# A change to a kernel

A Trainium2 kernel in raw Bass. Each change is traced through the code before it is run; then its result is given, and at the end why.

## The inputs

From the reference program:

~~~python
kernel_name = 'mk_metaformer_d2_conv_nhwc768_r2_d189d4'
~~~

The reference program's inputs, by name, type and shape:

~~~text
x: float32 [1, 32, 32, 384]
L0_conv_qkv_w: float32 [384, 1152]
L0_conv_qkv_b: float32 [1152]
L0_conv_proj_w: float32 [384, 384]
L0_conv_proj_b: float32 [384]
L0_conv_rel_pos_h: float32 [63, 32]
L0_conv_rel_pos_w: float32 [63, 32]
L0_ffn_Wr: float32 [384, 8]
L0_ffn_br: float32 [8]
L0_ffn_Wgu: float32 [8, 384, 768]
L0_ffn_bgu: float32 [8, 768]
L0_ffn_Wd: float32 [8, 384, 384]
L0_ffn_bd: float32 [8, 384]
L1_conv_w_qkv: float32 [640, 384]
L1_conv_w_out: float32 [384, 384]
L1_ffn_Wg_s: float32 [1, 384, 768]
L1_ffn_Wu_s: float32 [1, 384, 768]
L1_ffn_Wd_s: float32 [1, 768, 384]
L1_ffn_Wg_r: float32 [8, 384, 768]
L1_ffn_Wu_r: float32 [8, 384, 768]
L1_ffn_Wd_r: float32 [8, 768, 384]
L1_ffn_W_router: float32 [384, 8]
L1_ffn_expert_bias: float32 [8]
~~~

## The kernel

This version passes the check below. Parts that the changes do not touch are left out, as marked.

~~~python
from contextlib import ExitStack
import concourse.bass as bass
from concourse import mybir
F32 = mybir.dt.float32
F32R = mybir.dt.float32r
I32 = mybir.dt.int32
U32 = mybir.dt.uint32
ACT = mybir.ActivationFunctionType
ALU = mybir.AluOpType
AX = mybir.AxisListType
P = 128
GRID = 32
T = GRID * GRID
NT = T // P
C = 384
KC = C // P
D = 32
G = P // D
QK_SCALE = D ** -0.5
REL_SCALE = D ** 0.5
BANK = 512
HALF = T // BANK
WIN = 7
# ... lines 24 to 29 left out
class Steps:
    def __init__(self, eng, sem):
        self.eng, self.sem, self.n, self.off = eng, sem, 0, None
# ... lines 33 to 38 left out
    def enter(self, turn, per_turn):
        self.first, self.per = self.n, per_turn
        self.off = turn * per_turn
    def leave(self, turns):
        assert self.n - self.first == self.per
        self.off = None
        self.n = self.first + self.per * turns
class Moe:
    def __init__(self, layer, inner, slots):
        self.layer, self.I, self.slots = layer, inner, slots
# ... lines 49 to 51 left out
def build(nc, x, qkv_w, qk_b, v_b, proj_w, proj_b, rel_both, Wr0, br0, Wgu0, bgu0, Wd0, bd0,
          w_qkv1, w_out1, Wg_s, Wu_s, Wd_s, Wg_r, Wu_r, Wd_r, Wr1, br1, out):
    ctx = ExitStack()
    base = [nc.sbuf_base + (-nc.sbuf_base) % 64]
    top = [0]
    def sb(name, shape, dt=F32):
# ... lines 58 to 60 left out
        t = nc.alloc_sbuf_tensor_at(name, shape, dt, offset=base[0])
        base[0] += size + (-size) % 64
        top[0] = max(top[0], base[0])
        return t
    moes = [Moe(0, 384, 4), Moe(1, 768, 2)]
    with ctx:
        def sem(name):
            return ctx.enter_context(nc.semaphore(name))
        X = sb("X", [P, NT, C])
        lane = base[0]
        Xn = sb("Xn", [P, NT, C])
        expS = nc.alloc_sbuf_tensor_at("expS", [P, 4, 2 * BANK], F32, offset=lane)
        k_part0 = nc.alloc_sbuf_tensor_at("k_part0", [P, 2, 2, T], F32R, offset=lane)
        base[0] = lane + 4 * 4 * 2 * BANK
        XnT = sb("XnT", [P, KC, T])
        ident = sb("ident", [P, P])
        before = sb("before", [P, P])
        ones = sb("ones", [P, P])
# ... lines 79 to 85 left out
        mask_const = nc.alloc_sbuf_tensor_at("mask_const", [P, T], F32, offset=base[0])
# ... lines 87 to 111 left out
        shared_base = base[0]
# ... lines 113 to 115 left out
        relh_bd = sb("relh_bd", [P, REL, G])
        relw_bd = sb("relw_bd", [P, REL, G])
        rel_t = sb("rel_t", [P, 2, REL])
        rel_diff = nc.alloc_sbuf_tensor_at("rel_diff", [P, GRID, GRID, G], F32, offset=base[0])
        V = sb("V", [P, NT, C])
        sum_exp = sb("sum_exp", [P, BANK])
        weighted_exp = sb("weighted_exp", [P, BANK])
        nmax = sb("nmax", [P, KC, G * NT])
        nmax_part = sb("nmax_part", [P, 2, G, NT // HALF])
        attT = XnT
        arena = base[0]
        STACK = 4 * G * T
        def at(name, shape, offset, dt=F32):
            size = 4
            for n in shape[1:]:
                size *= n
            assert arena + offset + size <= nc.sbuf_usable_end, (name, arena + offset + size, nc.sbuf_usable_end)
            return nc.alloc_sbuf_tensor_at(name, shape, dt, offset=arena + offset)
        Q_HI, Q_LO, RH_HI, RH_LO, RW_HI, RW_LO = range(6)
        parts0 = at("parts0", [P, KC, 6, T], 0, F32R)
        PARTS = 4 * KC * 6 * T
        QA = [[at("QA00", [P, G, T], PARTS, F32R), at("QA01", [P, G, T], 0, F32R)]]
        KS = [[at("KS00", [P, G, T], PARTS + STACK, F32R), at("KS01", [P, G, T], STACK, F32R)]]
        QB = [[at("QB00", [P, G, T], PARTS + 2 * STACK, F32R), at("QB01", [P, G, T], 2 * STACK, F32R)]]
        zero_src = at("zero_src", [P, C], PARTS)
        q32 = at("q32", [P, KC, T], PARTS + 2 * STACK)
# ... lines 142 to 147 stand in the diff
        gated = [at("gated0", [P, 2, 768], 73728)]
        pre = at("pre", [P, 2, 768], 79872)
        hid = [at("hid0", [P, 2, 384], 86016)]
        hidT = [at("hidT0", [P, 2, 3, P], 89088)]
        ks1 = at("KS10", [P, G, T], 92160, F32R)
        KS.append([ks1, ks1])
        QA.append([at("QA10", [P, G, T], 108544, F32R), at("QA11", [P, G, T], STACK, F32R)])
        QB.append([at("QB10", [P, G, T], 0, F32R), at("QB11", [P, G, T], 2 * STACK, F32R)])
        q_part1 = at("q_part1", [P, KC, 2, T], 3 * STACK, F32R)
        k_part1 = at("k_part1", [P, 2, T], 73728, F32R)
        Wqkv.append(at("Wqkv1", [P, KC, C + 2 * P], 124928))
        Wproj.append(at("Wproj1", [P, KC, C], 128000))
        I1 = moes[1].I
        Wgu.append(at("Wgu1", [P, 2, KC, 2 * I1], 0))
        Wd.append(at("Wd1", [P, 2, I1 // P, C], 36864))
        shared_gu = at("shared_gu", [P, KC, 2 * I1], 55296)
        shared_d = at("shared_d", [P, I1 // P, C], 73728)
        gated.append(at("gated1", [P, 2, I1], 82944))
        hid.append(at("hid1", [P, 2, I1], 89088))
        hidT.append(at("hidT1", [P, 2, I1 // P, P], 95232))
        shared_hidT = at("shared_hidT", [P, I1 // P, T], 82944)
        shared_gate = at("shared_gate", [P, 2, BANK], 107520)
        xn_hi = at("xn_hi", [P, KC, T], 111616, F32R)
        slot_gu, slot_d = 4 * KC * 2 * I1, 4 * (I1 // P) * C
        gu_hi = at("gu_hi", [P, KC, 2 * I1], slot_gu, F32R)
        gu_lo = at("gu_lo", [P, KC, 2 * I1], 2 * (slot_gu + slot_d), F32R)
        assert 2 * 4 * T <= slot_d
        xn_lo = [at(f"xn_lo{kc}", [P, T], 2 * slot_gu + slot_d + 4 * T * kc, F32R) for kc in range(2)]
        xn_lo.append(at("xn_lo2", [P, T], 123904, F32R))
        base[0] = shared_base
# ... lines 178 to 181 left out
        assert base[0] <= arena, (base[0], arena)
        PS = ctx.enter_context(nc.psum_tensor("PS", [P, 8, BANK], F32))
# ... lines 184 to 216 left out
        parts_stored = sem("parts_stored")
# ... lines 218 to 222 left out
        v_biased = sem("v_biased")
        max_psum = sem("max_psum")
        max_done = sem("max_done")
        max_merged = sem("max_merged")
        nmax_psum = sem("nmax_psum")
        nmax_act = sem("nmax_act")
# ... lines 229 to 235 stand in the diff
        proj_dve = sem("proj_dve")
        xs_zeroed = sem("xs_zeroed")
        zero_ready = sem("zero_ready")
        logits_psum = sem("logits_psum")
        logits_act = sem("logits_act")
        route_psum = sem("route_psum")
# ... lines 242 to 279 left out
        PARTS_STORED = KC - 1
        K_DMAS = 2 * G
        def placed(dmas, layer, c):
            return 16 * sum(dmas[la][ch] for la in range(2) for ch in range(KC)
                            if (la, ch) <= (layer, c) and ch % 2 == c % 2)
        JOBS = [2 * KC * HALF + 16, (KC + 1) * HALF]
        def jobs(layer):
            if layer == 0:
                first = [("q", c, half) for half in range(HALF) for c in range(KC)]
                rel = [("relh", n, 0) for n in range(8)] + [("relw", n, 0) for n in range(8)]
                k = [("k", c, half) for c in range(KC) for half in range(HALF)]
                every = first + k[:HALF] + rel + k[HALF:]
# ... lines 292 to 297 left out
        LATE_JOBS = JOBS[0] - 2 * HALF
# ... lines 299 to 309 left out
        def units(layer):
            out = []
            for half in range(HALF):
                for kt in range(NT):
                    lo, hi = (0, NT - 1) if layer == 0 else (kt - 1, kt + 1)
                    lo, hi = max(lo, 4 * half), min(hi, 4 * half + 3)
                    if lo <= hi:
                        out.append((half, kt, (lo - 4 * half) * P, (hi + 1 - 4 * half) * P))
# ... lines 318 to 322 left out
            return parts0[:, :, RW_LO if lo else RW_HI, :].rearrange("p c (n r) -> p c r n", r=GRID)[:, :, 4 * a:4 * a + 4, :], src
        U = [len(units(0)), len(units(1))]
        PV_BEFORE = [0, KC * U[0]]
        TILES = G * NT // HALF
        BLOCKS = KC * HALF
        def pieces(hb):
            return TILES * HALF if 0 < hb < BLOCKS else TILES
# ... lines 330 to 335 stand in the diff
            return (0, T) if layer == 0 else (max(qt - 1, 0) * P, min(qt + 2, NT) * P)
# ... lines 337 to 342 stand in the diff
            if hb % BLOCKS == 0:
                return i, 0, T, 2 * (i % 3)
            if hb < BLOCKS:
                return i // HALF, i % HALF * BANK, (i % HALF + 1) * BANK, 4 + i % 2
            return i, 0, T, 4 + i % 2
        FIRST, TURNS = 2, (ROUTED_BLOCKS - 2 - 3) // 4
        LAST = FIRST + 4 * TURNS
# ... lines 350 to 364 left out
        def _(sp):
# ... lines 366 to 371 left out
            for g in range(G):
# ... lines 373 to 387 left out
            def place_heads(dst, rows, c, kind, done):
                order = "(g p) t -> p g t" if kind == "qk" else "(p g) t -> p g t"
                place(dst, rows.rearrange(order, g=G), done)
            def place_direct(dst, src, kind, done):
                for g in range(G):
                    rows = src[D * g:D * g + D] if kind == "qk" else src[g:P:G]
                    place(dst[:, g, :], rows.bitcast(F32), done)
            def place_same(dst, rows, done):
                place(dst, rows.rearrange("p (a t) -> p a t", a=1).broadcast_to([rows.shape[0], G, T]), done)
# ... lines 397 to 414 left out
            def store_parts(c):
                sp.dma_start(part_rows[c].rearrange("n p t -> p n t"), parts0[:, c].bitcast(F32)).then_inc(parts_stored, 16)
# ... lines 417 to 435 left out
            sp.dma_start(key_rows[0][0:1, :].rearrange("p (a n) -> p a n", n=P),
                         ones[D:D + 1, :].rearrange("p (a n) -> p a n", a=1).broadcast_to([1, T // P, P])).then_inc(const_stored, 16)
# ... lines 438 to 468 left out
            sp.wait_ge(parts_stored, 16 * PARTS_STORED)
# ... lines 470 to 474 left out
            sp.wait_ge(score_psum, 2 * U[0])
# ... lines 476 to 500 left out
            sp.wait_ge(score_psum, 2 * (PV_BEFORE[1] + U[1]))
# ... lines 502 to 511 left out
        def _(pool):
            st = Steps(pool, pool_step)
            st.wait(pool.memset(ident[:, :], 0.0))
            st.wait(pool.affine_select(out=ident[:, :], in_=ident[:, :], compare_op=ALU.not_equal, fill=1.0,
                                       base=0, pattern=[[-1, P]], channel_multiplier=1))
# ... lines 517 to 520 left out
            pool.wait_ge(rel_in, 16 * G)
            for g in range(G):
                rows = slice(D * g, D * g + D)
                st.wait(pool.tensor_scalar(relh_bd[rows, :, g], rel_t[rows, 0, :], REL_SCALE, None, ALU.mult))
                st.wait(pool.tensor_scalar(relw_bd[rows, :, g], rel_t[rows, 1, :], REL_SCALE, None, ALU.mult))
            window = bass.AP(relh_bd, 0, [[relh_bd[:, :, :].ap[0][0], P], [G, GRID], [G, GRID], [1, G]])
            first = relh_bd[:, 0:GRID, :].rearrange("p i (a g) -> p i a g", a=1).broadcast_to([P, GRID, GRID, G])
            st.wait(pool.tensor_tensor(rel_diff[:, :, :, :], window, first, ALU.subtract))
            pool.sem_inc(rel_ready, 1)
            st.wait(pool.memset(ones[:, :], 1.0))
            st.wait(pool.affine_select(out=before[:, :], in_=ones[:, :], compare_op=ALU.is_gt, fill=0.0,
                                       base=0, pattern=[[1, P]], channel_multiplier=-1))
            st.wait(pool.iota(iota_e[:, :], pattern=[[1, E]], base=0, channel_multiplier=0,
                              allow_small_or_imprecise_dtypes=True))
            st.wait(pool.iota(iota_blk[:, :], pattern=[[1, 32]], base=0, channel_multiplier=0,
                              allow_small_or_imprecise_dtypes=True))
            st.wait(pool.iota(thresholds[:, :], pattern=[[P, 8]], base=0, channel_multiplier=0,
# ... lines 538 to 542 left out
            st.wait(pool.affine_select(out=kc[D:2 * D], in_=kc[D:2 * D], compare_op=ALU.not_equal, fill=1.0,
                                       base=-(GRID - 1), pattern=[[1, GRID], [0, GRID]], channel_multiplier=1))
            st.wait(pool.affine_select(out=kc[2 * D:3 * D], in_=kc[2 * D:3 * D], compare_op=ALU.not_equal, fill=1.0,
                                       base=-(GRID - 1), pattern=[[0, GRID], [1, GRID]], channel_multiplier=1))
# ... lines 547 to 549 left out
            for lo, hi, start, slope in ((0, 3, 0, 0), (3, 28, 0, 1), (28, 32, 25, 0)):
                n = hi - lo
                for rows, by_row in ((slice(D, 2 * D), True), (slice(2 * D, 3 * D), False)):
                    view = mc[rows, lo:hi, :] if by_row else mc[rows, :, lo:hi]
                    pat = (lambda s: [[s, n], [0, GRID]]) if by_row else (lambda s: [[0, GRID], [s, n]])
                    st.wait(pool.affine_select(out=view, in_=view, compare_op=ALU.is_ge, fill=MASKED,
                                               base=GRID - 1 - start, pattern=pat(-slope), channel_multiplier=-1))
                    st.wait(pool.affine_select(out=view, in_=view, compare_op=ALU.is_ge, fill=MASKED,
                                               base=start + WIN - 1 - (GRID - 1), pattern=pat(slope),
                                               channel_multiplier=1))
            pool.sem_inc(pool_const, 1)
            for layer in range(2):
                if layer == 0:
                    pool.wait_ge(bias_in, 16 * 2)
                    pool.wait_ge(xn_ready, NT)
                    pool.tensor_tensor(X[:, :, :], X[:, :, :],
                                       p_bias[:, :].rearrange("p (a c) -> p a c", a=1).broadcast_to([P, NT, C]),
                                       ALU.add).then_inc(x_biased, 1)
                    for t in range(NT):
                        pool.wait_ge(v_copied, t + 1)
                        pool.tensor_tensor(V[:, t, :], V[:, t, :], v_bias[:, :], ALU.add).then_inc(v_biased, 1)
                if layer:
                    pool.wait_ge(job_dve, job_number(1, "k", 0))
# ... lines 573 to 588 stand in the diff
                        pool.dma_start(dst_gu[:, :, n * width:(n + 1) * width],
                                       src.rearrange("(k p) n -> p k n", p=P)).then_inc(done, 16)
                    pool.dma_start(dst_d, down.rearrange("(k p) n -> p k n", p=P)).then_inc(done, 16)
                def expert(e, slot):
                    one = lambda w: w[bass.ds(e, 1)].rearrange("a k n -> (a k) n")
                    gate_up, down = ([Wg_r, Wu_r], Wd_r) if layer else ([Wgu0], Wd0)
                    load_weights([one(w) for w in gate_up], one(down), Wgu[layer][:, slot], Wd[layer][:, slot], w_in)
# ... lines 596 to 618 left out
                for q in range(early, m.slots):
                    pool.wait_ge(w_in, W_BEFORE[layer] + q * W_LOAD[layer])
                    pool.wait_ge(shared_psum, HALF * m.IC)
# ... lines 622 to 638 left out
        def _(act):
            def ln_and_transposes(n):
                def root(half):
                    act.wait_ge(var_ready, 2 * n + half + 1)
                    tiles = slice(NT // 2 * half, NT // 2 * (half + 1))
                    act.activation(std[:, tiles], var_eps[:, tiles], ACT.Sqrt).then_inc(std_ready, 1)
                def copy(half, kc):
                    act.wait_ge(xT_psum, 6 * n + 3 * half + kc + 1)
                    act.activation(XnT[:, kc, half * BANK:(half + 1) * BANK], PS[:, 3 * half + kc, :],
                                   ACT.Copy).then_inc(xT_act, 1)
# ... lines 649 to 656 left out
            for layer in range(2):
# ... lines 658 to 660 left out
                for n, (kind, a, b) in enumerate(jobs(layer)):
                    act.wait_ge(job_psum, JOBS[0] * layer + n + 1)
                    bank = job_bank(layer, n)
                    cols = slice(b * BANK, (b + 1) * BANK)
                    if kind == "q":
# ... lines 666 to 669 left out
                        else:
                            act.activation(q_part(1, a, False)[:, cols], PS[:, bank, :], ACT.Copy).then_inc(hi_act, 1)
                        continue
                    if kind == "k":
# ... lines 674 to 678 left out
                        else:
                            act.activation(k_part(1, a, False)[:, cols], PS[:, bank, :], ACT.Copy).then_inc(hi_act, 1)
                        continue
                    dst, src = rel_views(kind, False, a, bank)
                    act.activation(dst, src, ACT.Copy).then_inc(hi_act, 1)
                base = PV_BEFORE[layer]
                def copy_rows(c, half, pair):
                    hb = BLOCKS * layer + HALF * c + half
                    if pair == 0:
                        act.wait_ge(nmax_psum, hb + 1)
                        act.wait_ge(b_in[c % 2], placed(B_DMAS, layer, c))
                    rows = 1 if layer == 0 else D
                    for g in (2 * pair, 2 * pair + 1):
# ... lines 692 to 713 stand in the diff
                if layer == 0:
                    act.wait_ge(k_stored, 16 * 2)
                per_half = U[layer] // HALF
                for c in range(KC):
                    for unit, (half, kt, lo, hi) in enumerate(units(layer)):
# ... lines 719 to 730 stand in the diff
                    act.wait_ge(shared_in, 16 * 3)
                    for f in chunks:
                        act.activation(chunk_of(gu_hi, f), chunk_of(shared_gu, f), ACT.Copy).then_inc(gu_hi_ready, 1)
                if layer:
                    round_weights(range(1))
                for half in range(HALF):
                    cols = slice(half * BANK, (half + 1) * BANK)
                    if layer:
                        if half:
                            act.wait_ge(xT_dve, 2 * (2 * layer + 2))
                        for kc in range(KC):
                            act.wait_ge(xT_act, 4 * (2 * layer + 1) + 3 + half)
                            act.activation(xn_hi[:, kc, cols], XnT[:, kc, cols], ACT.Copy).then_inc(xn_hi_ready, 1)
# ... lines 744 to 753 left out
                if layer:
                    for n in range(HALF * m.IC):
# ... lines 756 to 759 left out
                act.activation(warm[:, :], ones[:, 0:1], ACT.Silu if layer else ACT.Sigmoid)
                def copy_xT(b, par):
# ... lines 762 to 764 left out
                    act.activation(xbT[:, par].rearrange("p k n -> p (k n)"), PS[:, 6, 0:C], ACT.Copy).then_inc(bT_act, 1)
# ... lines 766 to 776 left out
                def copy_hT(b, par):
# ... lines 778 to 780 left out
                    act.activation(hidT[layer][:, par, 0:3].rearrange("p k n -> p (k n)"),
                                   PS[:, 3 * par, 0:3 * P], ACT.Copy).then_inc(hT_copied, 1)
# ... lines 783 to 794 left out
        def _(dve):
            st = Steps(dve, dve_step)
            def normalise(n, half, eps):
                tiles = range(NT // 2 * half, NT // 2 * (half + 1))
                ts = slice(tiles[0], tiles[-1] + 1)
                for t in tiles:
                    last = dve.bn_aggr(mv[:, t, :], stats[:, t, :])
                st.wait(last)
                dve.tensor_scalar(var_eps[:, ts], mv[:, ts, 1], eps, None, ALU.add).then_inc(var_ready, 1)
                dve.wait_ge(std_ready, 2 * n + half + 1)
                st.wait(dve.reciprocal(rstd[:, ts], std[:, ts]))
                for t in tiles:
                    dve.tensor_scalar(Xn[:, t, :], X[:, t, :], mv[:, t, 0:1], rstd[:, t:t + 1],
                                      ALU.subtract, ALU.mult).then_inc(xn_ready, 1)
            def copy_transposes(n):
                for kc in (1, 2):
                    dve.wait_ge(xT_psum, 6 * n + 3 + kc + 1)
                    dve.tensor_copy(XnT[:, kc, BANK:2 * BANK], PS[:, 3 + kc, :]).then_inc(xT_dve, 1)
# ... lines 813 to 817 left out
            for layer in range(2):
                if layer == 0:
                    for t in range(NT):
                        statistics(t, x_in[t // 2], 16)
                        if t % (NT // 2) == NT // 2 - 1:
                            normalise(0, t // (NT // 2), 1e-6)
# ... lines 824 to 826 left out
                for n, (kind, a, b) in enumerate(jobs(layer)):
                    bank = job_bank(layer, n)
                    cols = slice(b * BANK, (b + 1) * BANK)
                    dve.wait_ge(hi_act, JOBS[0] * layer + n + 1)
                    if kind in ("q", "k"):
# ... lines 832 to 834 left out
                        dve.scalar_tensor_tensor(part(layer, a, True)[:, cols], PS[:, bank, :], bias,
                                                 part(layer, a, False)[:, cols].bitcast(F32), ALU.add,
                                                 ALU.subtract).then_inc(job_dve, 1)
                    else:
                        dst, src = rel_views(kind, True, a, bank)
                        hi, _ = rel_views(kind, False, a, bank)
                        dve.tensor_tensor(dst, src, hi.bitcast(F32), ALU.subtract).then_inc(job_dve, 1)
                def maxima(hb, some):
                    for i in some:
                        j, k0, k1, bank = piece_place(hb, i)
                        c, g, qt = tile_of(hb, j)
                        lo, hi = keys_of(layer, qt)
# ... lines 847 to 849 left out
                        elif layer == 0:
                            src, dst = PS[:, bank, :], nmax_part[:, i % HALF, g, qt % (NT // HALF):qt % (NT // HALF) + 1]
                        else:
                            src, dst = PS[:, bank, 0:hi - lo], nmax[:, c, NT * g + qt:NT * g + qt + 1]
                        dve.tensor_reduce(dst, src, axis=AX.XY if hb == 0 else AX.X,
                                          op=ALU.max, negate=True).then_inc(max_done, 1)
                def merge(hb):
                    c, half = hb // HALF % KC, hb % HALF
                    dst = nmax[:, c, :].rearrange("p (g h n) -> p g h n", g=G, h=HALF)[:, :, half, :]
# ... lines 859 to 872 stand in the diff
                                merge(hb + 1)
                        if v == ROWS_AT[layer] and hb > first_block:
                            reciprocals(hb - 1, 1)
                reciprocals(end_block - 1, TAIL_CUTS)
                m = moes[layer]
                for t in range(NT):
# ... lines 879 to 881 left out
                    dve.tensor_tensor(X[:, t, :], X[:, t, :], PS[:, t, 0:C], ALU.add).then_inc(proj_dve, 1)
                    statistics(t, proj_dve, NT * layer + t + 1)
                    if t % (NT // 2) == NT // 2 - 1:
                        normalise(2 * layer + 1, t // (NT // 2), 1e-5)
                copy_transposes(2 * layer + 1)
                if layer:
                    for half in range(HALF):
                        cols = slice(half * BANK, (half + 1) * BANK)
# ... lines 890 to 909 left out
                dve.tensor_tensor(picked[:, :, :], chosen[:, 0], chosen[:, 1], ALU.add).then_inc(picked_ready, 1)
                dve.wait_ge(exp_gap, layer + 1)
                st.wait(dve.tensor_scalar(weight[:, 0, :], weight[:, 1, :], 1.0, None, ALU.add))
                st.wait(dve.reciprocal(weight[:, 0, :], weight[:, 0, :]))
                st.wait(dve.tensor_tensor(weight[:, 1, :], weight[:, 1, :], weight[:, 0, :], ALU.mult))
# ... lines 915 to 918 left out
                for r, shift in enumerate((1, 2, 4)):
                    src, dst = tile_cum[r], tile_cum[r + 1]
                    dve.tensor_copy(dst[:, 0:shift], src[:, 0:shift])
                    st.wait(dve.tensor_tensor(dst[:, shift:], src[:, shift:], src[:, :NT - shift], ALU.add))
                st.wait(dve.tensor_tensor(over[:, :, :], tile_cum[3][:, NT - 1, :].rearrange("p (e a) -> p e a", a=1).broadcast_to([P, E, 8]),
                                          thresholds[:, :].rearrange("p (a k) -> p a k", a=1).broadcast_to([P, E, 8]), ALU.is_gt))
                st.wait(dve.tensor_reduce(blk_cum[0][:, :], over[:, :, :], axis=AX.X, op=ALU.add))
                for r, shift in enumerate((1, 2, 4)):
                    src, dst = blk_cum[r], blk_cum[r + 1]
                    dve.tensor_copy(dst[:, 0:shift], src[:, 0:shift])
                    st.wait(dve.tensor_tensor(dst[:, shift:], src[:, shift:], src[:, :E - shift], ALU.add))
                st.wait(dve.tensor_tensor(start_row[:, :], blk_cum[3][:, :], blk_cum[0][:, :], ALU.subtract))
                st.wait(dve.tensor_scalar(start_row[:, :], start_row[:, :], float(P), None, ALU.mult))
                st.wait(dve.tensor_tensor(place[:, :, :], tile_cum[3][:, :, :], tile_cum[0][:, :, :], ALU.subtract))
                st.wait(dve.tensor_tensor(place[:, :, :], place[:, :, :], rank, ALU.add))
                st.wait(dve.tensor_tensor(place[:, :, :], place[:, :, :],
                                          start_row[:, :].rearrange("p (a e) -> p a e", a=1).broadcast_to([P, NT, E]), ALU.add))
                for k in range(TOP):
                    last = dve.tensor_tensor(place_k[:, k], place[:, :, :], chosen[:, k], ALU.mult)
                st.wait(last)
                st.wait(dve.tensor_reduce(row_f[:, :, :], place_k[:, :, :, :], axis=AX.X, op=ALU.add))
# ... lines 940 to 943 left out
                st.wait(dve.tensor_reduce(ord_f[:, 0:nr], blk_ge[:, 0:nr], axis=AX.X, op=ALU.add))
# ... lines 945 to 949 left out
                if layer:
                    for n in range(HALF * m.IC):
                        half, f = n // m.IC, n % m.IC
                        dve.wait_ge(shared_silu, n + 1)
                        dve.tensor_tensor(shared_hidT[:, f, half * BANK:(half + 1) * BANK], shared_gate[:, n % 2, :],
                                          PS[:, 2 * (n % 3) + 1, :], ALU.mult).then_inc(shared_hid, 1)
                    for t in range(NT):
                        dve.wait_ge(shared_y, t + 1)
                        dve.tensor_tensor(X[:, t, :], X[:, t, :], PS[:, 3 + t % 3, 0:C], ALU.add).then_inc(shared_added, 1)
# ... lines 959 to 964 left out
                def hidden(b, par):
                    I = m.I
                    if layer:
# ... lines 968 to 970 left out
                        dve.tensor_tensor(hid[layer][:, par, 0:I], gated[layer][:, par, 0:I], flat(3 * par, 3)[:, I:2 * I],
                                          ALU.mult).then_inc(hid_done, 1)
# ... lines 973 to 977 left out
                    st.wait(dve.tensor_tensor(pre[:, par, 0:2 * I], flat(3 * par, 2)[:, 0:2 * I],
                                              bgu[:, bass.ds(s, 1), :].rearrange("p a n -> p (a n)"), ALU.add))
# ... lines 980 to 984 left out
                    st.wait(dve.tensor_tensor(gated[layer][:, par, I:2 * I], gated[layer][:, par, 0:I], pre[:, par, 0:I], ALU.mult))
                    dve.scalar_tensor_tensor(hid[layer][:, par, 0:I], pre[:, par, I:2 * I], 1.0, gated[layer][:, par, I:2 * I],
                                             ALU.add, ALU.mult).then_inc(hid_done, 1)
                def stored_before(b, par):
                    return b * 8 + (layer * 16 * ((m.blocks + 1 - par) // 2) - 8 * par)
                def copy_y(b, par):
# ... lines 991 to 997 left out
                    else:
                        dve.tensor_tensor(yb[:, par, :], PS[:, 7, 0:C],
                                          bd[:, bass.ds(q % m.slots, 1), :].rearrange("p a n -> p (a n)"), ALU.add).then_inc(y_dve, 1)
# ... lines 1001 to 1021 left out
                for t in range(NT):
                    dve.wait_ge(got_in[t % 4], 64 * layer + 32 * (t // 4 + 1))
                    st.wait(dve.scalar_tensor_tensor(X[:, t, :], got[:, t % 4, 0, :], weight[:, 0, t:t + 1], X[:, t, :],
                                                     ALU.mult, ALU.add))
                    dve.scalar_tensor_tensor(X[:, t, :], got[:, t % 4, 1, :], weight[:, 1, t:t + 1], X[:, t, :],
                                             ALU.mult, ALU.add).then_inc(added, 1)
                    if layer == 0:
                        statistics(t, added, t + 1)
                        if t % (NT // 2) == NT // 2 - 1:
                            normalise(2, t // (NT // 2), 1e-6)
        @block.tensor
        def _(pe):
            pe.wait_ge(ident_ready, 1)
            def run_jobs(layer, first, end):
                pe.wait_ge(wq_in[layer], 16)
                for n, (kind, a, b) in list(enumerate(jobs(layer)))[first:end]:
# ... lines 1038 to 1040 left out
                    elif n >= 8:
                        evacuated(pe, layer, n - 8)
                    if kind in ("q", "k"):
# ... lines 1044 to 1046 left out
                        for kc in range(KC):
                            last = pe.matmul(PS[:, bank, :], Wqkv[layer][:, kc, col:col + P], XnT[:, kc, b * BANK:(b + 1) * BANK],
                                             start=kc == 0, stop=kc == KC - 1)
                    else:
                        if a == 0 and kind == "relh":
                            evacuated(pe, layer, HALF * KC - 1)
                            pe.wait_ge(rel_ready, 1)
                        for r in range(4):
# ... lines 1055 to 1058 left out
                            last = pe.matmul(PS[:, bank, r * KC * GRID:(r + 1) * KC * GRID].rearrange("p (c n) -> p c n", c=KC),
                                             table.rearrange("p j g -> p (j g)"), rhs, start=r == 0, stop=r == 3, skip_group_check=True)
                    last.then_inc(job_psum, 1)
            def transposes(n):
                layer = n // 2
                for half in range(HALF):
# ... lines 1065 to 1074 left out
                    if n % 2:
                        pe.wait_ge(const_in, 16 * 4)
                        pe.wait_ge(proj_dve, NT * layer + 7 + half)
                        for kc in range(KC):
                            last = pe.matmul(PS[0:E, 6 + half, :], router_w[:, layer, kc, :], XnT[:, kc, half * BANK:(half + 1) * BANK],
                                             start=kc == 0, stop=kc == KC - 1)
                        last.then_inc(logits_psum, 1)
                    elif half == 0:
                        run_jobs(layer, 0, EARLY_JOBS[layer])
            for layer in range(2):
# ... lines 1085 to 1099 left out
                def max_piece(hb, i):
                    j, k0, k1, bank = piece_place(hb, i)
                    c, g, qt = tile_of(hb, j)
                    number = max_before(hb) + i
                    lo, hi = keys_of(layer, qt)
                    lo, hi = max(lo, k0), min(hi, k1)
                    if hb % BLOCKS == 0:
                        if i >= 3:
                            pe.wait_ge(max_done, number - 2)
                    else:
                        if i == 0:
                            pe.wait_ge(nmax_act, 2 * hb)
                        pe.wait_ge(max_done, number if i == 0 else number - 1)
                    for k in range(lo, hi, BANK):
                        n = min(k + BANK, hi) - k
                        last = pe.matmul(PS[:, bank + (k - lo) // BANK, 0:n], QA[layer][c % 2][:, g, qt * P:(qt + 1) * P],
                                         KS[layer][c % 2][:, g, k:k + n], start=True, stop=True)
                    last.then_inc(max_psum, 1)
                def maxima_rows(hb):
                    if 0 < hb < BLOCKS:
# ... lines 1120 to 1122 left out
                    for n in range(NT // HALF):
                        for g in range(G):
                            c, column = hb // HALF % KC, NT * g + hb % HALF * (NT // HALF) + n
                            last = pe.matmul(PS[D * g:D * g + D, 4, n * P:(n + 1) * P],
                                             nmax[:, c, column:column + 1].broadcast_to([P, D]), ident[:, :],
                                             start=n == 0, stop=n == NT // HALF - 1, skip_group_check=True)
                    last.then_inc(nmax_psum, 1)
                def scores(c, u, pair):
                    half, kt, lo, hi = units(layer)[u]
                    use = 2 * (PV_BEFORE[layer] + U[layer] * c + u) + pair
                    if u % (U[layer] // 2) == 0:
                        pe.wait_ge(nmax_act, 2 * (BLOCKS * layer + HALF * c + half) + pair + 1)
                    if use >= 2:
                        pe.wait_ge(exp_done, use - 1)
                    for j in range(2):
                        g = 2 * pair + j
                        keys = KS[layer][c % 2][:, g, kt * P:(kt + 1) * P]
                        queries = slice(half * BANK + lo, half * BANK + hi)
                        pe.matmul(PS[:, 2 * pair + j, lo:hi], keys, QA[layer][c % 2][:, g, queries],
                                  start=True, stop=False)
# ... lines 1143 to 1168 stand in the diff
                for i in range(TILES):
                    max_piece(first_block, i)
                    if i % 2 == 1:
                        values(i // 2)
                maxima_rows(first_block)
                scores(0, 0, 0)
# ... lines 1175 to 1178 left out
                for c in range(KC):
                    for u in range(U[layer]):
                        half, v = u // (U[layer] // 2), u % (U[layer] // 2)
                        coming = first_block + HALF * c + half + 1
                        last_block = coming == first_block + BLOCKS
# ... lines 1184 to 1187 left out
                        after = (c, u + 1) if u + 1 < U[layer] else (c + 1, 0)
                        if after[0] < KC:
                            scores(*after, 0)
                        for i in some[:per]:
                            max_piece(coming, i)
                        if v == ROWS_AT[layer] and not last_block:
                            maxima_rows(coming)
                        if after[0] < KC:
                            scores(*after, 1)
# ... lines 1197 to 1205 stand in the diff
                        pe.wait_ge(wproj_in, 16 * (layer + 1))
                    for kc in range(KC):
                        last = pe.matmul(PS[:, t, 0:C], attT[:, kc, t * P:(t + 1) * P], Wproj[layer][:, kc, :],
                                         start=kc == 0, stop=kc == KC - 1)
                    last.then_inc(proj_psum, 1)
                m = moes[layer]
# ... lines 1212 to 1216 left out
                def ranks():
# ... lines 1218 to 1220 left out
                    pe.matmul(PS[:, 7, NT * E:2 * NT * E], ones[:, :], pk, start=True, stop=True).then_inc(rank_psum, 1)
# ... lines 1222 to 1224 left out
                else:
                    for n in range(HALF * m.IC):
                        half, f = n // m.IC, n % m.IC
                        cols = slice(half * BANK, (half + 1) * BANK)
# ... lines 1229 to 1232 left out
                        for up in range(2):
                            hidden = slice(up * m.I + f * P, up * m.I + (f + 1) * P)
# ... lines 1235 to 1241 left out
                    pe.wait_ge(shared_hid, HALF * m.IC)
# ... lines 1243 to 1258 left out
                def gate_up(b, par):
# ... lines 1260 to 1264 left out
                    for lo in range(0, width, BANK):
                        n = min(BANK, width - lo)
                        for kc in range(KC):
                            last = pe.matmul(PS[:, 3 * par + lo // BANK, 0:n], xbT[:, par, kc, :],
# ... lines 1269 to 1330 left out
~~~

## The check

Each version is built for the chip and then run in the instruction-level simulator with its race detector on. The run must end, and the outputs must be finite and agree with the reference within bounds. A version can fail by a data race, a semaphore race, a deadlock, NaN or inf, wrong values, a read of memory that it has not written, or a refusal by the build. The simulator fills memory that was never written with NaN and refuses most reads of bytes that still belong to an earlier tile. The race detector takes semaphore waits and drains, with what follows from them, as order. Queue order serves between TensorE's matmuls and transposes, except in the row-tile case below; on another engine it does not order a compute instruction's write after an earlier compute instruction's read, whatever the distance. It also counts as data races, when nothing orders them, two engines on one PSUM bank and 32-partition quadrant, reads included; two matmuls from different row tiles of one tiling mode into one bank and quadrant; and two Pool instructions in which different Q7 cores both read or both write the same 16 partitions, the cores being counted from each operand's start partition. A wait on an engine's compute instruction covers its earlier compute instructions. Most reads of SBUF or PSUM bytes last written under another tensor's name are refused, padding included.

## Change 1, to the kernel above

~~~diff
--- before.py
+++ after.py
@@ -142,6 +142,10 @@
         key_const = at("key_const", [P, T], PARTS + 2 * STACK + 4 * KC * T)
         Wqkv = [at("Wqkv0", [P, KC, 3 * C], PARTS + 3 * STACK)]
         Wproj = [at("Wproj0", [P, KC, C], PARTS + 3 * STACK)]
+        sum_exp2 = at("sum_exp2", [P, BANK], PARTS + 3 * STACK + 4 * KC * C)
+        weighted_exp2 = at("weighted_exp2", [P, BANK], PARTS + 3 * STACK + 4 * KC * C + 4 * BANK)
+        exp_acc = at("exp_acc", [P, 2, G, BANK], 2 * PARTS // KC)
+        expS2 = at("expS2", [P, 2, 2 * BANK], 2 * PARTS // KC + 4 * 2 * G * BANK)
         Wgu, Wd = [at("Wgu0", [P, 4, KC, 768], 0)], [at("Wd0", [P, 4, 3, C], 36864)]
         bgu = at("bgu", [P, 4, 768], 55296)
         bd = at("bd", [P, 4, C], 67584)
@@ -229,7 +233,11 @@
         score_psum = sem("score_psum")
         exp_done = sem("exp_done")
         pv_done = sem("pv_done")
-        pv_copied = sem("pv_copied")
+        added_dve = sem("added_dve")
+        added_pool = sem("added_pool")
+        sums_psum = sem("sums_psum")
+        weighted_copied = sem("weighted_copied")
+        sums_copied = sem("sums_copied")
         inverted = sem("inverted")
         normalised = sem("normalised")
         proj_psum = sem("proj_psum")
@@ -330,6 +338,7 @@
         def max_before(hb):
             return sum(pieces(n) for n in range(hb))
         TAIL_CUTS = 4
+        SUMS_AT = [2, 0]
         TILE_UNITS = [6, 3]
         ROWS_AT = [6, 3]
         def keys_of(layer, qt):
@@ -337,6 +346,20 @@
         def pieces_at(hb, v):
             n, count = TILE_UNITS[hb // BLOCKS], pieces(hb)
             return range(count * v // n, count * (v + 1) // n) if v < n else range(0)
+        def exp_tile(layer, c, u):
+            n = (U[0] * c + u) % 3 if layer == 0 else u % 2
+            return expS2[:, :, :] if n == 2 else expS[:, 2 * n:2 * n + 2, :]
+        def norm_buffers(hb):
+            return (sum_exp2, weighted_exp2) if hb < BLOCKS and hb % 2 else (sum_exp, weighted_exp)
+        PER_HALF = U[0] // HALF
+        def adds_of(hb):
+            return PER_HALF - 1 if hb < BLOCKS - 1 else PER_HALF - 2
+        def adds_through(hb, v):
+            return sum(adds_of(n) for n in range(hb)) + min(max(v, 1), adds_of(hb))
+        def dve_heads(hb):
+            return 1 if hb < BLOCKS - 1 else 2
+        def normalised_before(hb):
+            return (BLOCKS - 1 + TAIL_CUTS) * (hb // BLOCKS) + hb % BLOCKS
         def tile_of(hb, j):
             return hb // HALF % KC, j // (NT // HALF), hb % HALF * (NT // HALF) + j % (NT // HALF)
         def piece_place(hb, i):
@@ -573,16 +596,41 @@
                     for dst, src in ((KS[1][0][0:D], k_part(1, 0, False)), (KS[1][0][3 * D:P], k_part(1, 0, True))):
                         for g in range(G):
                             pool.dma_start(dst[:, g, :].bitcast(F32), src[D * g:D * g + D].bitcast(F32)).then_inc(k_in[1], 16)
-                for hb in range(BLOCKS):
-                    cuts = TAIL_CUTS if hb == BLOCKS - 1 else 1
+                def accumulate(hb, v):
+                    if v == 0 or v > adds_of(hb):
+                        return
+                    c, u, first = hb // HALF, hb % HALF * PER_HALF + v, dve_heads(hb)
+                    if v == 1 and hb >= 2:
+                        pool.wait_ge(sums_psum, hb - 1)
+                    if v > 1:
+                        pool.wait_ge(added_pool, adds_through(hb, v) - 1)
+                    for pair in range(2):
+                        if pair == 0 and first == 2:
+                            continue
+                        g0 = max(2 * pair, first)
+                        heads = slice(g0 % 2 * BANK, 2 * BANK)
+                        acc = exp_acc[:, hb % 2, g0:2 * pair + 2, :].rearrange("p g n -> p (g n)")
+                        pool.wait_ge(exp_done, 2 * (PER_HALF * hb + v) + pair + 1)
+                        older = exp_tile(0, c, u - 1)[:, pair, heads] if v == 1 else acc
+                        last = pool.tensor_tensor(acc, older, exp_tile(0, c, u)[:, pair, heads], ALU.add)
+                    last.then_inc(added_pool, 1)
+                def normalise(hb, cuts):
                     n = BANK // cuts
+                    sums, weighted = norm_buffers(hb)
                     for i in range(cuts):
-                        pool.wait_ge(inverted, (BLOCKS - 1 + TAIL_CUTS) * layer + hb + i + 1)
+                        pool.wait_ge(inverted, normalised_before(hb) + i + 1)
                         at_half = hb % HALF * BANK + i * n
-                        pool.tensor_tensor(attT[:, hb // HALF, at_half:at_half + n], weighted_exp[:, i * n:(i + 1) * n],
-                                           sum_exp[:, i * n:(i + 1) * n], ALU.mult).then_inc(normalised, 1)
+                        pool.tensor_tensor(attT[:, hb // HALF % KC, at_half:at_half + n], weighted[:, i * n:(i + 1) * n],
+                                           sums[:, i * n:(i + 1) * n], ALU.mult).then_inc(normalised, 1)
+                for hb in range(BLOCKS * layer, BLOCKS * (layer + 1)):
+                    if layer == 0:
+                        for v in range(PER_HALF):
+                            accumulate(hb, v)
+                    if hb > BLOCKS * layer:
+                        normalise(hb - 1, 1)
+                normalise(BLOCKS * (layer + 1) - 1, TAIL_CUTS)
                 m = moes[layer]
-                pool.wait_ge(pv_done, PV_BEFORE[layer] + KC * U[layer])
+                pool.wait_ge(sums_psum, BLOCKS * (layer + 1))
                 def load_weights(gate_up, down, dst_gu, dst_d, done):
                     for n, src in enumerate(gate_up):
                         width = 2 * m.I // len(gate_up)
@@ -692,22 +740,34 @@
                         last = act.activation(QB[layer][c % 2][D:D + rows, g, half * BANK:(half + 1) * BANK],
                                               PS[D * g:D * g + rows, 4, :], ACT.Copy)
                     last.then_inc(nmax_act, 1)
-                def unit_exp(c, unit, par, lo, hi, pair):
+                def unit_exp(c, unit, lo, hi, pair):
                     act.wait_ge(score_psum, unit * 2 + (2 * base + c * (2 * U[layer]) + pair + 1))
-                    if pair == 0 and not (layer == 0 and c == 0 and unit < 2):
-                        act.wait_ge(pv_done, unit + (c * U[layer] + base - 1))
-                    act.activation(expS[:, 2 * par + pair, :].rearrange("p (b n) -> p b n", b=2)[:, :, lo:hi],
+                    number = c * U[layer] + unit
+                    if pair == 0 and layer:
+                        act.wait_ge(pv_done, base + number - 1)
+                    elif pair == 0 and number >= 3:
+                        hb, v = divmod(number - 3, PER_HALF)
+                        act.wait_ge(pv_done, number - 2)
+                        act.wait_ge(added_dve, adds_through(hb, v))
+                        act.wait_ge(added_pool, adds_through(hb, v))
+                    elif pair == 0 and number == 2:
+                        act.wait_ge(parts_stored, 16 * PARTS_STORED)
+                    act.activation(exp_tile(layer, c, unit)[:, pair, :].rearrange("p (b n) -> p b n", b=2)[:, :, lo:hi],
                                    PS[:, 2 * pair:2 * pair + 2, lo:hi], ACT.Exp, scale=QK_SCALE).then_inc(exp_done, 1)
                 v_width = C if layer == 0 else P
                 for t in range(NT):
                     act.wait_ge(v_psum, NT * layer + t + 1)
                     act.activation(V[:, t, 0:v_width], PS[:, 6 + t % 2, 0:v_width], ACT.Copy).then_inc(v_copied, 1)
-                def copy_sums(c, half):
-                    act.wait_ge(pv_done, PV_BEFORE[layer] + U[layer] * c + U[layer] // 2 * (half + 1))
-                    if layer or c or half:
-                        act.wait_ge(normalised, (BLOCKS - 1 + TAIL_CUTS) * layer + HALF * c + half)
-                    act.activation(sum_exp[:, :], PS[:, 7, :], ACT.Copy).then_inc(pv_copied, 1)
-                    act.activation(weighted_exp[:, :], PS[:, 6, :], ACT.Copy).then_inc(pv_copied, 1)
+                def copy_weighted(hb):
+                    c, half = hb // HALF % KC, hb % HALF
+                    act.wait_ge(pv_done, base + U[layer] * c + U[layer] // 2 * (half + 1))
+                    kept = 2 if layer == 0 else 1
+                    if layer or hb >= kept:
+                        act.wait_ge(normalised, normalised_before(hb - kept + 1) if hb != BLOCKS else normalised_before(hb))
+                    act.activation(norm_buffers(hb)[1][:, :], PS[:, 6, :], ACT.Copy).then_inc(weighted_copied, 1)
+                def copy_sums(hb):
+                    act.wait_ge(sums_psum, hb + 1)
+                    act.activation(norm_buffers(hb)[0][:, :], PS[:, 7, :], ACT.Copy).then_inc(sums_copied, 1)
                 act.activation(warm[:, :], ones[:, 0:1], ACT.Exp)
                 copy_rows(0, 0, 0)
                 copy_rows(0, 0, 1)
@@ -719,12 +779,16 @@
                         v = unit % per_half
                         next_rows = v == per_half - 1 and HALF * c + half + 1 < BLOCKS
                         for pair in range(2):
-                            unit_exp(c, unit, unit % 2, lo, hi, pair)
+                            unit_exp(c, unit, lo, hi, pair)
                             if next_rows:
                                 copy_rows(c + half, 1 - half, pair)
+                        hb = BLOCKS * layer + HALF * c + half
                         if v == 0 and (c or half):
-                            copy_sums(c - (half == 0), 1 - half)
-                copy_sums(KC - 1, 1)
+                            copy_weighted(hb - 1)
+                        if v == SUMS_AT[layer] and (c or half):
+                            copy_sums(hb - 1)
+                copy_sums(BLOCKS * (layer + 1) - 1)
+                copy_weighted(BLOCKS * (layer + 1) - 1)
                 m = moes[layer]
                 ln_and_transposes(2 * layer + 1)
                 def round_weights(chunks):
@@ -859,14 +923,29 @@
                     dve.wait_ge(max_done, max_before(hb + 1))
                     dve.tensor_tensor(dst, nmax_part[:, 0], nmax_part[:, 1], ALU.min).then_inc(max_merged, 1)
                 def reciprocals(hb, cuts):
-                    dve.wait_ge(pv_copied, 2 * (hb + 1))
-                    n = BANK // cuts
+                    dve.wait_ge(sums_copied, hb + 1)
+                    n, sums = BANK // cuts, norm_buffers(hb)[0]
                     for i in range(cuts):
-                        dve.reciprocal(sum_exp[:, i * n:(i + 1) * n], sum_exp[:, i * n:(i + 1) * n]).then_inc(inverted, 1)
+                        dve.reciprocal(sums[:, i * n:(i + 1) * n], sums[:, i * n:(i + 1) * n]).then_inc(inverted, 1)
+                def accumulate(hb, v):
+                    if v == 0 or v > adds_of(hb):
+                        return
+                    c, u = hb // HALF, hb % HALF * PER_HALF + v
+                    heads = dve_heads(hb)
+                    acc = exp_acc[:, hb % 2, 0:heads, :].rearrange("p g n -> p (g n)")
+                    dve.wait_ge(exp_done, 2 * (PER_HALF * hb + v) + 1)
+                    if v == 1 and hb >= 2:
+                        dve.wait_ge(sums_psum, hb - 1)
+                    if v > 1:
+                        dve.wait_ge(added_dve, adds_through(hb, v) - 1)
+                    older = exp_tile(0, c, u - 1)[:, 0, 0:heads * BANK] if v == 1 else acc
+                    dve.tensor_tensor(acc, older, exp_tile(0, c, u)[:, 0, 0:heads * BANK], ALU.add).then_inc(added_dve, 1)
                 first_block, end_block = BLOCKS * layer, BLOCKS * (layer + 1)
                 maxima(first_block, range(TILES))
                 for hb in range(first_block, end_block):
                     for v in range(U[layer] // HALF):
+                        if layer == 0:
+                            accumulate(hb, v)
                         if hb + 1 < end_block:
                             maxima(hb + 1, pieces_at(hb + 1, v))
                             if layer == 0 and v == TILE_UNITS[0] - 1:
@@ -1143,26 +1222,44 @@
                         last = pe.matmul(PS[:, 2 * pair + j, lo:hi], keys, QB[layer][c % 2][:, g, queries],
                                          start=False, stop=True)
                     last.then_inc(score_psum, 1)
-                def probabilities(u, g):
+                def probabilities(c, u, g):
                     half, kt, lo, hi = units(layer)[u]
-                    return expS[:, 2 * (u % 2) + g // 2, (g % 2) * BANK + lo:(g % 2) * BANK + hi]
+                    return exp_tile(layer, c, u)[:, g // 2, (g % 2) * BANK + lo:(g % 2) * BANK + hi]
                 def weighted(c, u):
                     half, kt, lo, hi = units(layer)[u]
                     first, last_one = u % (U[layer] // 2) == 0, (u + 1) % (U[layer] // 2) == 0
                     pe.wait_ge(exp_done, 2 * (PV_BEFORE[layer] + U[layer] * c + u + 1))
                     if first and (layer or c or half):
-                        pe.wait_ge(pv_copied, 2 * (2 * (KC * layer + c) + half))
+                        pe.wait_ge(weighted_copied, 2 * (KC * layer + c) + half)
                     for g in range(G):
                         vcol = P * c + D * g if layer == 0 else D * g
-                        pe.matmul(PS[D * g:D * g + D, 6, lo:hi], V[:, kt, vcol:vcol + D], probabilities(u, g),
-                                  start=first, stop=last_one, skip_group_check=True)
+                        last = pe.matmul(PS[D * g:D * g + D, 6, lo:hi], V[:, kt, vcol:vcol + D], probabilities(c, u, g),
+                                         start=first, stop=last_one, skip_group_check=True)
+                    last.then_inc(pv_done, 1)
                 def sums(c, u):
                     half, kt, lo, hi = units(layer)[u]
                     first, last_one = u % (U[layer] // 2) == 0, (u + 1) % (U[layer] // 2) == 0
+                    if first:
+                        pe.wait_ge(sums_copied, 2 * (KC * layer + c) + half)
                     for g in range(G):
-                        last = pe.matmul(PS[D * g:D * g + D, 7, lo:hi], ones[:, 0:D], probabilities(u, g),
+                        last = pe.matmul(PS[D * g:D * g + D, 7, lo:hi], ones[:, 0:D], probabilities(c, u, g),
                                          start=first, stop=last_one, skip_group_check=True)
-                    last.then_inc(pv_done, 1)
+                    if last_one:
+                        last.then_inc(sums_psum, 1)
+                def totals(hb):
+                    end = hb == BLOCKS - 1
+                    pe.wait_ge(added_dve, adds_through(hb, PER_HALF))
+                    pe.wait_ge(added_pool, adds_through(hb, PER_HALF))
+                    if hb:
+                        pe.wait_ge(sums_copied, hb)
+                    for g in range(G):
+                        last = pe.matmul(PS[D * g:D * g + D, 7, :], ones[:, 0:D], exp_acc[:, hb % 2, g, :],
+                                         start=True, stop=not end, skip_group_check=True)
+                    if end:
+                        for g in range(G):
+                            last = pe.matmul(PS[D * g:D * g + D, 7, :], ones[:, 0:D], probabilities(KC - 1, U[0] - 1, g),
+                                             start=False, stop=True, skip_group_check=True)
+                    last.then_inc(sums_psum, 1)
                 pe.wait_ge(a_in[0], placed(A_DMAS, layer, 0))
                 pe.wait_ge(k_in[layer], 16 * K_DMAS)
                 first_block = BLOCKS * layer
@@ -1197,9 +1294,14 @@
                         for i in some[per:2 * per]:
                             max_piece(coming, i)
                         weighted(c, u)
-                        sums(c, u)
+                        if layer:
+                            sums(c, u)
+                        elif v == 1 and (c or half):
+                            totals(HALF * c + half - 1)
                         for i in some[2 * per:]:
                             max_piece(coming, i)
+                if layer == 0:
+                    totals(BLOCKS - 1)
                 for t in range(NT):
                     pe.wait_ge(normalised, (BLOCKS - 1 + TAIL_CUTS) * layer + (BLOCKS - 1 if t < NT // HALF else BLOCKS + t - NT // HALF))
                     if t == 0:
~~~

### Trace

1. Hunks in order.
- Arena: adds `sum_exp2`, `weighted_exp2`, `exp_acc`, `expS2`.
- Semaphores: `pv_copied` goes; `added_dve`, `added_pool`, `sums_psum`, `weighted_copied`, `sums_copied` come.
- Helpers: `SUMS_AT = [2, 0]`, `exp_tile`, `norm_buffers`, `adds_of`, `adds_through`, `dve_heads`, `normalised_before`.
- Pool: `accumulate`, `normalise`; the weight-load wait moves to `sums_psum`.
- - ScalarE: `unit_exp` waits, `copy_sums` split in two, both called in the tail.
- VectorE: `reciprocals` waits `sums_copied`; `accumulate` added.
- PE: `pv_done` moves to `weighted`, `sums` only in layer 1, `totals` in layer 0 (bank 7).

2. Bytes. PARTS = 4·3·6·1024 = 73728 and STACK = 16384. `sum_exp2` is 127488..129536 and `weighted_exp2` is 129536..131584, both inside Wqkv0 (122880..136704) and past Wproj0 (ends 127488). `exp_acc` is 49152..65536 and `expS2` is 65536..73728; together they are exactly `parts0[:, 2]`. QA01, KS01 and QB01 end at 49152. Nothing grows the arena, so space closes.

3. Operands. The Pool adds and products use SBUF only; the copies out of PSUM are on ScalarE; the matmuls read F32 tiles with F32 `ones`. `exp_acc` heads are flattened over adjacent dims. With `dve_heads` = 1, VectorE takes head 0 and Pool takes head 1 by `slice(BANK, 2 * BANK)` and then heads 2 and 3. At hb = 5 VectorE takes 0 and 1, Pool 2 and 3. All four heads are covered.

4. Does layer 0 tile reuse hold? U[0] = 16 and PER_HALF = 8. At number 3, `divmod(0, 8)` gives (0, 0); the wait is pv_done 1 and one add on each engine, and add v=1 reads tiles 0 and 1. At number 20, (2, 1) gives 7+7+1 = 15 adds. At number 47, (5, 4) gives 35+4 = 39. Each covers the last reader of tile number−3. Tile 47 is never added; `totals(5)` multiplies it directly. This closes.

5. Can layer 0 stall? `accumulate(hb, v)` on VectorE waits exp (hb, v) pair 0, and the adds which that exp needs are all of earlier units. `totals(hb-1)` is issued at v=1 of hb and needs adds of hb−1. ScalarE copies it at v=2, the reciprocal is at v=6, and `normalise(hb-1)` follows Pool's adds of hb. `copy_weighted(2)` stands at hb=3 and waits normalised 1, which Pool reaches after its adds of hb=1. No cycle is found.

6. Layer 1 has `pv_done` ahead of `sums`. Does unit n's exp overwrite a tile that `sums(n-2)` still reads? The wait is `pv_done >= base + number - 1`, which covers only `weighted(n-2)`. The exp also waits `score_psum` of unit n; those matmuls are issued in iteration n−1, after `sums(n-2)`. The PSUM skill page says matmuls start and complete in program order, and a wait on a compute instruction covers earlier compute instructions of the engine. This closes.

7. First writes over `parts0[:, 2]`. ScalarE waits `parts_stored` only at `number == 2`, which guards `expS2`. Is `exp_acc` guarded too? VectorE's `accumulate(0, 1)` waits `exp_done` 3, an exp of unit 1, issued before that ScalarE wait. It writes 49152 onward, which `store_parts(2)` would read. The printed VectorE and Pool lines carry no `parts_stored` wait. Which parts are stored, and whether the c=0 placements imply completion, stands in lines left out. This is a likely race, not provable here.

8. `sums` buffers in layer 0. `copy_sums(5)` precedes `copy_weighted(5)` in the tail. Is `normalise(3)`, the last reader of `sum_exp2`, ordered before it? `totals(5)` waits `added_pool` through hb=5; those adds follow `normalise(3)` on Pool, and `copy_sums(5)` waits sums_psum 6. Ordered.

9. The same tail in layer 1. `norm_buffers(hb)` returns `(sum_exp, weighted_exp)` for every hb ≥ 6, so there is one buffer pair. In the loop `copy_weighted(hb-1)` runs at v=0 ahead of `copy_sums(hb-1)` (`SUMS_AT[1]` = 0), so its `normalised` wait guards both copies. For hb=10, at the start of block 11, it waits `normalised_before(10)` = 9·1+4 = 13: nine from layer 0 plus blocks 6 to 9.

10. After the loop stand `copy_sums(BLOCKS * (layer + 1) - 1)` and then `copy_weighted(...)`. `copy_sums(11)` waits only `act.wait_ge(sums_psum, 12)` and writes `sum_exp`. The wait for block 10, `normalised_before(11)` = 9+5 = 14, sits in `copy_weighted(11)`, one call later. Users of block 10's `sum_exp` are VectorE's `reciprocals(10, 1)`, issued at v=3 of hb=11, and Pool's `normalise(10, 1)`, which reads it after `inverted`.

11. Does sums_psum 12 imply those users have finished? It comes from `sums(2, 9)`. Block 11's `sums` waits `sums_copied` 11, done by ScalarE's `copy_sums(10)` and not by the reciprocal. `weighted` waits `exp_done` and `weighted_copied` 11. `scores` waits `nmax_act` and `exp_done`. There are no max pieces during hb=11, since `last_block` holds and `maxima` is skipped under `hb + 1 < end_block`; Pool makes no adds in layer 1. ScalarE's exps wait only `score_psum` and `pv_done`. So no path leads from `reciprocals(10)` or `normalise(10)` to `copy_sums(11)`.

12. Might the reverse order hold? `reciprocals(10)` waits only sums_copied 11, so it is not after `copy_sums(11)` either. The ScalarE write and the VectorE read-write and Pool read of `sum_exp` are unordered. In layer 0 the second buffer and Pool's adds hid this; layer 1 has neither.

13. Other waits. `copy_weighted(6)` waits `normalised_before(6)` = 9, all of layer 0. Pool's weight load waits sums_psum 6, which follows the last `exp_acc` and `expS2` reads: Wgu0, Wd0, bgu and bd may then take those bytes. The projection still waits `normalised` with unchanged counts, matching 5 + TAIL_CUTS = 9 per layer.

14. Ranking. The layer 1 tail race on `sum_exp` follows wholly from printed lines and lacks order on any schedule. The `exp_acc` overwrite of parts still being stored would come earlier in the run but rests on unseen lines; it is the same kind of failure. No stall, illegal operand or count error competes. The forecast is a reported data race.

Verdict before the run: it fails with a data race (chance of passing: 5 in 100).

### Result

The version failed with a data race.

~~~text
RaceCondition: Single-core race (core 0)
WRITE(exp_acc_124) without proper synchronization with prior op READ(parts0_110) that updates parts_stored to 32, but this WRITE only waited on parts_stored >= 0. The prior op is SDMA packets on HWDGE queue of SP (qSPDynamicHW) engines 0,1,2,3,4,5,6,7,8,9,10,11,12,13,14,15 (#66 on engine 0).
Prior Instruction I-241 :  SP DMACopy out=[dt.float32@part_rows_set+1572864:[[1024, 128], [131072, 6], [1, 1024]]] in=[dt.float32@parts0_110_set+12288:[[18432, 128], [1024, 6], [1, 1024]]] queue=qSPDynamicHW mode=Copy oob_is_err=True cce_op=AluOpType.bypass single_packet=False ant_dge_precooked=True  update:S[parts_stored]+=16
Current Instruction I-705 :  PL TensorTensor wait:S[exp_done]>=3 out=[dt.float32@exp_acc_124_set+512:[[4096, 128], [1, 512]]] in=[dt.float32@expS_51_set+512:[[4096, 128], [1, 512]], dt.float32@expS_51_set+2560:[[4096, 128], [1, 512]]] op=AluOpType.add 
~~~

## Trying a fix

Step 7: Pool's I-705 writes `exp_acc` after only `exp_done` 3, while I-241 still reads `parts0[:, 2]` for `parts_stored` 32. VectorE's `accumulate(0, 1)` lacks that wait too. Both engines need it. Steps 10 to 12 show `copy_sums(11)` needs its missing `normalised` wait.

~~~diff
--- before.py
+++ after.py
@@ -601,4 +601,6 @@
                         return
                     c, u, first = hb // HALF, hb % HALF * PER_HALF + v, dve_heads(hb)
+                    if hb == 0 and v == 1:
+                        pool.wait_ge(parts_stored, 16 * PARTS_STORED)
                     if v == 1 and hb >= 2:
                         pool.wait_ge(sums_psum, hb - 1)
@@ -768,4 +770,6 @@
                 def copy_sums(hb):
                     act.wait_ge(sums_psum, hb + 1)
+                    if layer:
+                        act.wait_ge(normalised, normalised_before(hb))
                     act.activation(norm_buffers(hb)[0][:, :], PS[:, 7, :], ACT.Copy).then_inc(sums_copied, 1)
                 act.activation(warm[:, :], ones[:, 0:1], ACT.Exp)
@@ -933,4 +937,6 @@
                     c, u = hb // HALF, hb % HALF * PER_HALF + v
                     heads = dve_heads(hb)
+                    if hb == 0 and v == 1:
+                        dve.wait_ge(parts_stored, 16 * PARTS_STORED)
                     acc = exp_acc[:, hb % 2, 0:heads, :].rearrange("p g n -> p (g n)")
                     dve.wait_ge(exp_done, 2 * (PER_HALF * hb + v) + 1)
~~~

Both first writers of `exp_acc` now wait for the full count 32, which ScalarE already needs before `expS2`. In layer 1 `copy_sums(11)` waits `normalised` 14, reached through block 10's reciprocal and product, so neither wait closes a cycle. The remaining risk is in left-out lines: a load of `bgu` or `bd`, whose bytes lie under `exp_acc` and `expS2`, may be gated by an event too early for the new tiles. That risk is moderate. Chance of passing: 77 in 100.

The patched version failed with a data race.

~~~text
RaceCondition: Single-core race (core 0)
READ(weighted_exp2_123) without proper synchronization with prior op WRITE(weighted_exp2_123) which is Activation instruction #181, but this READ is only synchronized with Activation instructions through #180.
Prior Instruction I-1811 : ACT Activation wait:S[normalised]>=4 out=[dt.float32@weighted_exp2_123_set:[[512, 128], [1, 512]]] in=[dt.float32@PS_set+3072:[[4096, 128], [1, 512]], 0, 1, 0] func=ActivationFunctionType.Copy  update:S[weighted_copied]++1
Current Instruction I-907 :  PL TensorTensor wait:S[inverted]>=6 out=[dt.float32@XnT_53_set+2560:[[3072, 128], [1, 128]]] in=[dt.float32@weighted_exp2_123_set:[[512, 128], [1, 128]], dt.float32@sum_exp2_122_set:[[512, 128], [1, 128]]] op=AluOpType.mult  update:S[normalised]++1
~~~

### A second try, on top of the first

The first fault is gone, and a second one that it hid now shows. I-907 is Pool's `normalise(5, TAIL_CUTS)` with i = 0: `normalised_before(5)` + 1 gives its `inverted` 6. It reads `weighted_exp2`, which ScalarE's I-1811, `copy_weighted(5)` with `normalised` 4, writes. The change put `copy_sums` before `copy_weighted` in ScalarE's tail. `reciprocals` waits only `sums_copied`, so `inverted` covers ScalarE up to `copy_sums(5)`, instruction 180, and not 181. Inside the loop `copy_weighted` comes first, so only the two tails have this gap: blocks 5 and 11. A repair has to order `copy_weighted(hb)` before Pool's product. Pool is the reader, so a wait for `weighted_copied` hb + 1 there serves both tails and keeps the intended tail order; `hb` runs through both layers, as the semaphore's count does.

~~~diff
--- before.py
+++ after.py
@@ -620,4 +620,5 @@
                     n = BANK // cuts
                     sums, weighted = norm_buffers(hb)
+                    pool.wait_ge(weighted_copied, hb + 1)
                     for i in range(cuts):
                         pool.wait_ge(inverted, normalised_before(hb) + i + 1)
~~~

Pool now waits 6 and 12 in the tails, so each product follows its `weighted` copy. `copy_weighted(hb)` needs only products of earlier blocks, which stand before this wait on Pool, so no cycle arises. For other blocks the count is already met by the order inside ScalarE's loop. A later fault in layer 1 or under the left-out `bgu` and `bd` loads could still show, since the run may have stopped before reaching them. Chance of passing: 80 in 100.

The patched version passed the check.

The run confirms the four waits together; it was not made on a chip. They cure both reported faults. The VectorE wait and the layer 1 `normalised` wait were not tested alone. Calling `copy_weighted` first in the tail would also order the product, though no run tried it. "needs only products of earlier blocks" is false: `copy_weighted` also waits `pv_done`. No cycle follows, since the Pool adds behind that count stand before this wait. "The remaining risk is in left-out lines" is false too: the second fault stood in printed lines, and the `bgu` and `bd` risk was a guess at left-out ones.

## Why change 1 failed

A compute write over bytes that a DMA still reads has to be ordered after that DMA's completion, which its full count shows. The message applies that rule, and the Trainium skill's DMA page agrees that the full increment is the completion signal. Before the change no `exp_acc` or `expS2` lay over `parts0[:, 2]`.

On a chip a late store would put exponentials into the stored rows. Nothing orders the two, though no run shows that a chip meets it.

The second fault falls under another rule: a wait on an engine's compute instruction covers its earlier compute instructions, not its later ones. Before the change both copies raised `pv_copied`, and `reciprocals` waited `2 * (hb + 1)`. So `inverted` carried the order of both copies to Pool. The split left it carrying the copy of the sums and whatever stands before that on ScalarE.

The trace in hindsight. Right kind, but the cause ranked first was another one. Step 7 reached the reported bytes, wait and engines and left it "likely", since the SP lines are left out; the message settles it.

Steps 9 to 12 put the layer 1 `sum_exp` race first. Recounted, it holds in the printed code: `copy_sums(11)` lacks the wait for 14. No run reported it; the patched version removes it with a wait on `normalised` in `copy_sums` for layer 1.

Steps 8 and 10 saw that the tail calls `copy_sums` before `copy_weighted`, but the trace missed that Pool's `normalise` could then read `weighted` on `inverted` alone. The second run reported that race, and the patched version adds `pool.wait_ge(weighted_copied, hb + 1)`.

One detail of step 13 is false: Wgu0 ends at byte 36864, below `exp_acc`, so only Wd0, bgu and bd take those bytes. The order it states holds.

To carry over. When new scratch is laid over a buffer that a DMA still stores, check that each engine's first write to it is ordered after the DMA's completion, which its full count shows; a wait on one engine covers what follows it there and what is ordered after that, and nothing else. When one copy semaphore is split in two, recheck each consumer that needs both copies, above all where the copy order differs from the loop's, as in the tail here.
